# Token rows for the expert sort widened to a named row length, in SBUF, in the arenas and in the DRAM sort buffer

A Trainium2 kernel in raw Bass, reviewed for correctness before it was run.

## The reference

~~~python
import numpy as np
import jax
import jax.numpy as jnp
def _softmax(x, axis=-1):
    return jax.nn.softmax(x, axis=axis)
def _gelu(x):
    return jax.nn.gelu(x, approximate=True)
def _silu(x):
    return jax.nn.silu(x)
def _sigmoid(x):
    return jax.nn.sigmoid(x)
def _layernorm(x, axis=-1, eps=1e-05):
    m = jnp.mean(x, axis=axis, keepdims=True)
    v = jnp.var(x, axis=axis, keepdims=True)
    return (x - m) / jnp.sqrt(v + eps)
def _scatter_add(tgt, idx, src, axis=0):
    return tgt.at[idx].add(src)
def _segment_sum(src, seg, n):
    return jax.ops.segment_sum(src, seg, n)
kernel_name = 'mk_xattn_ffn_d1_seqx_r8_e67ccd'
def setup_inputs(seed: int=0):
    np.random.seed(seed)
    _w = jnp.asarray
    def _rec_inputs():
        import jax
        import jax.numpy as jnp
        _rk = jax.random.key(seed)
        x = 6.313e-05 + 0.9998 * jax.random.normal(jax.random.fold_in(_rk, 1), (4, 512, 128), jnp.float32)
        _lenS = 512 - jax.random.randint(jax.random.fold_in(_rk, 7), (4,), 0, max(1, 512 // 4) + 1, jnp.int32)
        _lenS2 = 77 - jax.random.randint(jax.random.fold_in(_rk, 8), (4,), 0, max(1, 77 // 4) + 1, jnp.int32)
        _ctx_1024P = jax.random.normal(jax.random.fold_in(_rk, 11), (4, 16, 128), jnp.float32)
        _ctx_1024c = jax.random.dirichlet(jax.random.fold_in(_rk, 511), 0.3 * jnp.ones((16,), jnp.float32), (4, 77))
        _ctx_1024t = jnp.einsum('bsk,bkd->bsd', _ctx_1024c, _ctx_1024P)
        _ctx_1024t = _ctx_1024t * jax.lax.rsqrt(jnp.mean(jnp.square(_ctx_1024t)) + 1e-12) * 0.953939
        ctx_1024 = -0.000214406 + 1.00034 * (_ctx_1024t + 0.3 * jax.random.normal(jax.random.fold_in(_rk, 611), (4, 77, 128), jnp.float32))
        return (x, ctx_1024)
    x, ctx_1024 = _rec_inputs()
    def _L0_xattn_setup():
        import jax, jax.numpy as jnp
        import numpy as np
        from jax import lax
        BIG = jnp.float32(1e+30)
        def _pairwise_euclidean(a, b):
            aa = jnp.sum(a * a, axis=-1)[:, None]
            bb = jnp.sum(b * b, axis=-1)[None, :]
            ab = a @ b.T
            return jnp.sqrt(jnp.maximum(aa + bb - 2.0 * ab, 0.0))
        def _dtw_cost(D):
            row0 = jnp.cumsum(D[0])
            def row_step(prev_row, d_row):
                first = d_row[0] + prev_row[0]
                def col_step(left, inp):
                    d_ij, up, diag = inp
                    r = d_ij + jnp.minimum(jnp.minimum(up, left), diag)
                    return (r, r)
                _, rest = lax.scan(col_step, first, (d_row[1:], prev_row[1:], prev_row[:-1]))
                row = jnp.concatenate([first[None], rest])
                return (row, row)
            _, rows = lax.scan(row_step, row0, D[1:])
            return jnp.concatenate([row0[None], rows], axis=0)
        def _backtrack(R, T1, T2):
            L = T1 + T2 - 1
            def step(carry, _):
                i, j, done = carry
                valid = jnp.logical_not(done)
                cd = jnp.where((i > 0) & (j > 0), R[jnp.maximum(i - 1, 0), jnp.maximum(j - 1, 0)], BIG)
                cu = jnp.where(i > 0, R[jnp.maximum(i - 1, 0), j], BIG)
                cl = jnp.where(j > 0, R[i, jnp.maximum(j - 1, 0)], BIG)
                choice = jnp.argmin(jnp.stack([cd, cu, cl]))
                ni = jnp.where(choice <= 1, i - 1, i)
                nj = jnp.where((choice == 0) | (choice == 2), j - 1, j)
                at_origin = (i == 0) & (j == 0)
                ni = jnp.where(at_origin, 0, ni)
                nj = jnp.where(at_origin, 0, nj)
                return ((ni, nj, done | at_origin), (i, j, valid))
            init = (jnp.int32(T1 - 1), jnp.int32(T2 - 1), jnp.bool_(False))
            _, (i_idx, j_idx, valid) = lax.scan(step, init, None, length=L)
            return (i_idx, j_idx, valid)
        def _align_one(small, large):
            T_small, d = small.shape
            T_large = large.shape[0]
            D = _pairwise_euclidean(small, large)
            R = _dtw_cost(D)
            i_idx, j_idx, valid = _backtrack(R, T_small, T_large)
            contrib = small[i_idx] * valid[:, None].astype(small.dtype)
            expanded = jnp.zeros((T_large, d), dtype=small.dtype).at[j_idx].add(contrib)
            return expanded
        key = jax.random.key(seed)
        k1, k2 = jax.random.split(key)
        teacher = jax.random.normal(k1, (16, 50, 128), dtype=jnp.float32)
        student = jax.random.normal(k2, (16, 75, 128), dtype=jnp.float32)
        return {'teacher_features': teacher, 'student_features': student}
    _L0_xattn_all = _L0_xattn_setup()
    _L0_xattn_in = {k: v for k, v in _L0_xattn_all.items() if k in ()}
    del _L0_xattn_all
    def _L0_ffn_setup():
        import jax, jax.numpy as jnp
        import numpy as np
        H = 128
        I = 4 * H
        E = 8
        K = 2
        B, S = (2, 128)
        STD = 0.02 / np.sqrt(H)
        key = jax.random.key(seed)
        ks = jax.random.split(key, 8)
        x = jax.random.normal(ks[0], (B, S, H), dtype=jnp.float32)
        gate_w = jax.random.normal(ks[1], (H, E), dtype=jnp.float32) * STD
        bias = jnp.zeros((E,), dtype=jnp.float32)
        up_w = jax.random.normal(ks[2], (E, H, I), dtype=jnp.float32) * STD
        up_b = jnp.zeros((E, I), dtype=jnp.float32)
        down_w = jax.random.normal(ks[3], (E, I, H), dtype=jnp.float32) * STD
        down_b = jnp.zeros((E, H), dtype=jnp.float32)
        sw_up = jax.random.normal(ks[4], (H, I), dtype=jnp.float32) * STD
        sb_up = jnp.zeros((I,), dtype=jnp.float32)
        sw_down = jax.random.normal(ks[5], (I, H), dtype=jnp.float32) * STD
        sb_down = jnp.zeros((H,), dtype=jnp.float32)
        return {'x': x, 'gate_w': gate_w, 'bias': bias, 'up_w': up_w, 'up_b': up_b, 'down_w': down_w, 'down_b': down_b, 'sw_up': sw_up, 'sb_up': sb_up, 'sw_down': sw_down, 'sb_down': sb_down}
    _L0_ffn_all = _L0_ffn_setup()
    _L0_ffn_in = {k: v for k, v in _L0_ffn_all.items() if k in ('gate_w', 'bias', 'up_w', 'up_b', 'down_w', 'down_b', 'sw_up', 'sb_up', 'sw_down', 'sb_down')}
    del _L0_ffn_all
    return {'x': x, 'ctx_1024': ctx_1024, 'L0_ffn_gate_w': _L0_ffn_in['gate_w'], 'L0_ffn_bias': _L0_ffn_in['bias'], 'L0_ffn_up_w': _L0_ffn_in['up_w'], 'L0_ffn_up_b': _L0_ffn_in['up_b'], 'L0_ffn_down_w': _L0_ffn_in['down_w'], 'L0_ffn_down_b': _L0_ffn_in['down_b'], 'L0_ffn_sw_up': _L0_ffn_in['sw_up'], 'L0_ffn_sb_up': _L0_ffn_in['sb_up'], 'L0_ffn_sw_down': _L0_ffn_in['sw_down'], 'L0_ffn_sb_down': _L0_ffn_in['sb_down']}
def reference(x, ctx_1024, L0_ffn_gate_w, L0_ffn_bias, L0_ffn_up_w, L0_ffn_up_b, L0_ffn_down_w, L0_ffn_down_b, L0_ffn_sw_up, L0_ffn_sb_up, L0_ffn_sw_down, L0_ffn_sb_down):
    import jax
    import jax.numpy as jnp
    def _L0_xattn_ref(teacher_features, student_features):
        import jax, jax.numpy as jnp
        import numpy as np
        from jax import lax
        BIG = jnp.float32(1e+30)
        def _pairwise_euclidean(a, b):
            aa = jnp.sum(a * a, axis=-1)[:, None]
            bb = jnp.sum(b * b, axis=-1)[None, :]
            ab = a @ b.T
            return jnp.sqrt(jnp.maximum(aa + bb - 2.0 * ab, 0.0))
        def _dtw_cost(D):
            row0 = jnp.cumsum(D[0])
            def row_step(prev_row, d_row):
                first = d_row[0] + prev_row[0]
                def col_step(left, inp):
                    d_ij, up, diag = inp
                    r = d_ij + jnp.minimum(jnp.minimum(up, left), diag)
                    return (r, r)
                _, rest = lax.scan(col_step, first, (d_row[1:], prev_row[1:], prev_row[:-1]))
                row = jnp.concatenate([first[None], rest])
                return (row, row)
            _, rows = lax.scan(row_step, row0, D[1:])
            return jnp.concatenate([row0[None], rows], axis=0)
        def _backtrack(R, T1, T2):
            L = T1 + T2 - 1
            def step(carry, _):
                i, j, done = carry
                valid = jnp.logical_not(done)
                cd = jnp.where((i > 0) & (j > 0), R[jnp.maximum(i - 1, 0), jnp.maximum(j - 1, 0)], BIG)
                cu = jnp.where(i > 0, R[jnp.maximum(i - 1, 0), j], BIG)
                cl = jnp.where(j > 0, R[i, jnp.maximum(j - 1, 0)], BIG)
                choice = jnp.argmin(jnp.stack([cd, cu, cl]))
                ni = jnp.where(choice <= 1, i - 1, i)
                nj = jnp.where((choice == 0) | (choice == 2), j - 1, j)
                at_origin = (i == 0) & (j == 0)
                ni = jnp.where(at_origin, 0, ni)
                nj = jnp.where(at_origin, 0, nj)
                return ((ni, nj, done | at_origin), (i, j, valid))
            init = (jnp.int32(T1 - 1), jnp.int32(T2 - 1), jnp.bool_(False))
            _, (i_idx, j_idx, valid) = lax.scan(step, init, None, length=L)
            return (i_idx, j_idx, valid)
        def _align_one(small, large):
            T_small, d = small.shape
            T_large = large.shape[0]
            D = _pairwise_euclidean(small, large)
            R = _dtw_cost(D)
            i_idx, j_idx, valid = _backtrack(R, T_small, T_large)
            contrib = small[i_idx] * valid[:, None].astype(small.dtype)
            expanded = jnp.zeros((T_large, d), dtype=small.dtype).at[j_idx].add(contrib)
            return expanded
        return jax.vmap(_align_one)(teacher_features, student_features)
    def _L0_ffn_ref(x, gate_w, bias, up_w, up_b, down_w, down_b, sw_up, sb_up, sw_down, sb_down):
        import jax, jax.numpy as jnp
        import numpy as np
        H = 128
        I = 4 * H
        E = 8
        K = 2
        B, S = (2, 128)
        STD = 0.02 / np.sqrt(H)
        b, s, h = x.shape
        xf = x.reshape(-1, h)
        T = xf.shape[0]
        scores = jax.nn.sigmoid(xf @ gate_w + bias)
        top_scores, top_idx = jax.lax.top_k(scores, K)
        top_scores = top_scores / (jnp.sum(top_scores, axis=-1, keepdims=True) + 1e-06)
        w = jnp.zeros((T, E), dtype=xf.dtype).at[jnp.arange(T)[:, None], top_idx].add(top_scores)
        up = jnp.einsum('th,ehi->tei', xf, up_w) + up_b
        hact = jax.nn.gelu(up, approximate=False)
        eo = jnp.einsum('tei,eih->teh', hact, down_w) + down_b
        combined = jnp.einsum('teh,te->th', eo * 0.1, w)
        shared = (jax.nn.gelu(xf @ sw_up + sb_up, approximate=False) @ sw_down + sb_down) * 0.1
        out = (shared + combined).reshape(b, s, h)
        out = out / (jnp.max(jnp.abs(out), axis=-1, keepdims=True) + 1e-06)
        return out
    x = x + _L0_xattn_ref(ctx_1024, _layernorm(x, axis=-1))
    x = x + _L0_ffn_ref(_layernorm(x, axis=-1), L0_ffn_gate_w, L0_ffn_bias, L0_ffn_up_w, L0_ffn_up_b, L0_ffn_down_w, L0_ffn_down_b, L0_ffn_sw_up, L0_ffn_sb_up, L0_ffn_sw_down, L0_ffn_sb_down)
    return x
_drawn_inputs = setup_inputs
def setup_inputs(seed=0):
    import zlib
    import numpy as np
    out = dict(_drawn_inputs(seed))
    spreads = {'L0_ffn_bias': (0.0, 0.1),
     'L0_ffn_up_b': (0.0, 0.8),
     'L0_ffn_down_b': (0.0, 0.1),
     'L0_ffn_sb_up': (0.0, 0.8),
     'L0_ffn_sb_down': (0.0, 0.1)}
    factors = {'L0_ffn_up_w': 8.0, 'L0_ffn_down_w': 8.0, 'L0_ffn_sw_up': 8.0, 'L0_ffn_sw_down': 8.0}
    for name, (base, spread) in spreads.items():
        noise = np.random.default_rng([zlib.crc32(name.encode()), seed]).standard_normal(out[name].shape)
        drawn = base * np.exp(spread * noise) if base else spread * noise
        out[name] = jnp.asarray(drawn.astype(out[name].dtype))
    for name, factor in factors.items():
        out[name] = (out[name] * factor).astype(out[name].dtype)
    return out
~~~

## The kernel before

This version passed the check below.

Parts that the change does not touch are left out, as marked.

~~~python
from contextlib import ExitStack
import concourse.bass as bass
from concourse import mybir
F32 = mybir.dt.float32
F16 = mybir.dt.float16
U32 = mybir.dt.uint32
ALU = mybir.AluOpType
ACT = mybir.ActivationFunctionType
AX_X = mybir.AxisListType.X
P = 128
B, S, H = 4, 512, 128
SMALL = 77
TILES = B * S // P
TPB = S // P
BLOCKS = 16
W = S // BLOCKS
STEPS = SMALL + BLOCKS - 1
LANES = B * BLOCKS
DIST_BOUNDS = 0, 4, 16, 40, STEPS
BPT = BLOCKS // TPB
PATH_BOUNDS = STEPS, 64, 40, 16, *range(BPT * (TPB - 1), -1, -BPT)
PAIRS = 2 * (W + 1)
POOL_TILES = 0, 2, 2, 1
DVE_TILES = 1, 2, 2, 3
PAD = BLOCKS - 1
PITCH = B * S
DRAM_ROWS = SMALL + 2 * PAD + (B - 1) * BLOCKS
BIG = 1e30
EPS = 1e-5
E, TOP = 8, 2
I = 4 * H
NCH = I // P
SLOTS = 2
S_SLOTS = 3
S_LAG = NCH + 2
UNROLL = 4
HALVES = 2
ET = 2 * P
PARTS = ET // P
TILES_EACH = B * S // ET
EXPERT_TILES = (TOP * B * S + E * (ET - 1)) // ET
LOADED_TILES = -(-EXPERT_TILES // SLOTS) * SLOTS
ROUNDS = LOADED_TILES // SLOTS
WSCALE = 256.0
OUT_SCALE = 0.1
def build(nc, x, ctx_in, gate_w, gate_b, up_w, up_b, down_w, down_b, sw_up, sb_up, sw_down, sb_down, out):
    with ExitStack() as stack:
        def sb(name, shape, dt=F32):
            return stack.enter_context(nc.sbuf_tensor(name, shape, dt))
        def sem(name):
            return stack.enter_context(nc.semaphore(name))
        banks = [stack.enter_context(nc.psum_tensor(f"bank{i}", [P, 512], F32)) for i in range(8)]
        arena_a = sb("arena_a", [P, STEPS * (W + 1)])
        arena_b = sb("arena_b", [P, max((STEPS + 1) * (W + 1), S_SLOTS * NCH * S // 2)])
        arena_c = sb("arena_c", [P, STEPS * (W + 1)])
        arena_d = sb("arena_d", [P, STEPS * PAIRS])
        dsk = arena_a[0:LANES, :].rearrange("l (s w) -> l s w", w=W + 1)
        cost = arena_b[0:LANES, 0:(STEPS + 1) * (W + 1)].rearrange(
            "l (s w) -> l s w", w=W + 1)
        best = arena_c[0:LANES, :].rearrange("l (s w) -> l s w", w=W + 1)
        arena_f = sb("arena_f", [P, STEPS * PAIRS])
        arena_g = sb("arena_g", [P, (STEPS + 1) * PAIRS])
        goes_on = arena_d[0:LANES, :].rearrange("l (s c) -> l s c", c=PAIRS)
        leaves = arena_f[0:LANES, :].rearrange("l (s c) -> l s c", c=PAIRS)
        path = arena_g[0:LANES, :].rearrange("l (s c) -> l s c", c=PAIRS)
        path_cells = arena_b[0:LANES, 0:STEPS * W].rearrange("l (s w) -> l s w", w=W)
        inflow = sb("inflow", [LANES, PAIRS])
        edge = sb("edge", [LANES, 2])
        ends = sb("ends", [LANES, 2, B])
        end_lane = sb("end_lane", [LANES, 2])
        big = sb("big", [PAD, S])
        x_sb = sb("x_sb", [P, TILES, H])
        ctx_sb = sb("ctx_sb", [SMALL, B, H])
        ident = sb("ident", [P, P])
        ones = sb("ones", [P, SMALL])
        scale_up = sb("scale_up", [P, P])
        minus_one = sb("minus_one", [P, P], F16)
        eps = sb("eps", [P, 1])
        stats = sb("stats", [P, TILES, 6])
        mv = sb("mv", [P, TILES, 2])
        sd = sb("sd", [P, TILES])
        rstd = sb("rstd", [P, TILES])
        shift = sb("shift", [P, TILES])
        row_and_place = sb("row_and_place", [P, TILES, H + 2])
        y = row_and_place[:, :, 0:H]
        yT = arena_f[:, 0:B * S].rearrange("p (b s) -> p b s", s=S)
        ysqT = arena_f[:, B * S:2 * B * S].rearrange("p (b s) -> p b s", s=S)
        ctxm2T = sb("ctxm2T", [P, B, SMALL])
        ctxsq = sb("ctxsq", [SMALL, H])
        aa = sb("aa", [SMALL, B])
        dist = sb("dist", [SMALL, B, S])
        path_rows = dist
        x2 = sb("x2", [P, TILES, H])
        is_up = arena_g[0:LANES, 0:STEPS * W].rearrange("l (s w) -> l s w", w=W)
        stage = sb("stage", [P, 2, I])
        up_hi = sb("up_hi", [P, (E + 1) * I], F16)
        up_lo = sb("up_lo", [P, (E + 1) * I], F16)
        down_hi = sb("down_hi", [P, (E + 1) * I], F16)
        down_lo = sb("down_lo", [P, (E + 1) * I], F16)
        gate_ld = sb("gate_ld", [P, E])
        gate_hi = sb("gate_hi", [P, E], F16)
        gate_lo = sb("gate_lo", [P, E], F16)
        gate_b_sb = sb("gate_b_sb", [P, E])
        bias_ld = sb("bias_ld", [(E + 1) * NCH, P])
        up_bias = sb("up_bias", [P, E + 1, NCH])
        tile_bias = sb("tile_bias", [P, EXPERT_TILES, NCH])
        down_b_all = sb("down_b_all", [E + 1, H])
        same_token = sb("same_token", [P, TILES, E])
        logits = sb("logits", [P, TILES, E])
        score = sb("score", [P, TILES, E])
        score2 = sb("score2", [P, TILES, E])
        top = sb("top", [P, TOP, TILES])
        is_top = sb("is_top", [P, TILES, E])
        met = sb("met", [P, TILES, E])
        pick = sb("pick", [P, TOP, TILES, E])
        picked = sb("picked", [P, TILES, E], F16)
        denom = sb("denom", [P, TILES])
        part = sb("part", [P, TOP, TILES, E])
        gates = sb("gates", [P, TILES, E + 1])
        not_earlier = sb("not_earlier", [P, P], F16)
        ones16 = sb("ones16", [P, P], F16)
        carry_on = sb("carry_on", [P, E, TILES])
        thresholds = sb("thresholds", [P, TILES_EACH])
        tile_no = sb("tile_no", [P, EXPERT_TILES])
        running = sb("running", [P, E, TILES])
        offset = sb("offset", [P, E, TILES])
        exceeds = sb("exceeds", [P, E, TILES_EACH])
        tiles_of = sb("tiles_of", [P, E])
        tiles_upto = sb("tiles_upto", [P, E])
        tiles_before = sb("tiles_before", [P, E])
        place = sb("place", [P, TILES, E])
        slot = sb("slot", [P, TOP * TILES], U32)
        past = sb("past", [P, EXPERT_TILES, E])
        started = sb("started", [P, EXPERT_TILES, E])
        tile_expert_f = sb("tile_expert_f", [1, EXPERT_TILES])
        tile_expert = sb("tile_expert", [1, EXPERT_TILES], U32)
        yT_hi = arena_a[:, 0:TILES * P // 2].bitcast(F16)
        yT_lo = arena_a[:, TILES * P // 2:TILES * P].bitcast(F16)
        by_token = arena_b[:, 0:TILES * H], arena_c[:, 0:TILES * H]
        acc = arena_d[:, 0:TILES * H]
        gatesT = ysqT[0:E + 1, :, :].rearrange("e b s -> e (b s)")
        def within(arena, start, shape, dt=F32):
            n = 1
            for m in shape:
                n *= m
            n = n // 2 if dt == F16 else n
            view = arena[:, start:start + n]
            view = view.bitcast(F16) if dt == F16 else view
            names = " ".join("abc"[:len(shape)])
            sizes = dict(zip("abc", shape))
            return view.rearrange(f"p ({names}) -> p {names}", **sizes), start + n
        x_flat = x_sb[:].rearrange("p n d -> p (n d)")
        total, at = within(x_flat, 0, (2, TPB, H))
        result, at = within(x_flat, at, (2, TPB, H))
        hid, at = within(arena_f, 0, (SLOTS, HALVES, I * PARTS // HALVES))
        hid_hi, at = within(arena_d, TILES * H, (SLOTS, HALVES, I * PARTS // HALVES), F16)
        shared_hi, _ = within(arena_b, 0, (S_SLOTS, NCH, S), F16)
        y_row, at = within(arena_d, at, (SLOTS, PARTS, H))
        xT_hi, at = within(arena_d, at, (SLOTS, ET), F16)
        xT_lo, at = within(arena_a, TILES * P, (SLOTS, ET), F16)
        hid_lo, at = within(arena_g, 0, (SLOTS, HALVES, I * PARTS // HALVES), F16)
        shared_g, at = within(arena_g, at, (2, S))
        shared_lo, at = within(arena_g, at, (S_SLOTS, NCH, S), F16)
        x_row, at = within(arena_g, at, (SLOTS, PARTS, H + 2))
        row_and_place2, at = within(arena_c, 0, (TILES, H + 2))
        weight = row_and_place[:, :, H + 1], row_and_place2[:, :, H + 1]
        padding = sb("padding", [P, H + 2])
        result_weight = sb("result_weight", [P, EXPERT_TILES * PARTS])
        result_place = sb("result_place", [P, EXPERT_TILES * PARTS], U32)
        peak = sb("peak", [P, B, TPB])
        peak_eps = sb("peak_eps", [P, B, TPB])
        inv_peak = sb("inv_peak", [P, B, TPB])
        dist_dram = nc.dram_tensor("dist_dram", (DRAM_ROWS, PITCH), F32, kind="Internal")
        path_dram = nc.dram_tensor("path_dram", (DRAM_ROWS, PITCH), F32, kind="Internal")
        sorted_dram = nc.dram_tensor("sorted_dram", (LOADED_TILES * ET, H + 2), F32, kind="Internal")
        expert_dram = nc.dram_tensor("expert_dram", (TOP * B * S, H), F32, kind="Internal")
        x_in = [sem(f"x_in{b}") for b in range(B)]
        ctx_ld = sem("ctx_ld")
        small_ld = sem("small_ld")
        stage_ld = [sem(f"stage_ld{i}") for i in range(2)]
        const_ready = sem("const_ready")
        pads_ready = sem("pads_ready")
        big_ready = sem("big_ready")
        ffn_const_ready = sem("ffn_const_ready")
        pool_step = sem("pool_step")
        stats_ready = sem("stats_ready")
        var_ready = sem("var_ready")
        sd_ready = sem("sd_ready")
        rstd_ready = sem("rstd_ready")
        y_ready = sem("y_ready")
        yT_in_psum = sem("yT_in_psum")
        yT_ready = sem("yT_ready")
        ctxT_in_psum = sem("ctxT_in_psum")
        ctxT_ready = sem("ctxT_ready")
        aa_ready = sem("aa_ready")
        d2_in_psum = sem("d2_in_psum")
        d2_ready = sem("d2_ready")
        dist_ready = sem("dist_ready")
        pad_out = sem("pad_out")
        dist_out = sem("dist_out")
        dsk_in = [sem(f"dsk_in{k}") for k in range(len(DIST_BOUNDS) - 1)]
        lanes_ready = sem("lanes_ready")
        inputs_ready = sem("inputs_ready")
        back_inputs_ready = sem("back_inputs_ready")
        cost_ready = sem("cost_ready")
        cells_ready = sem("cells_ready")
        marks_ready = sem("marks_ready")
        last_mask = sem("last_mask")
        compared = sem("compared")
        path_ready = sem("path_ready")
        path_out = [sem(f"path_out{k}") for k in range(len(PATH_BOUNDS) - 1)]
        rows_in = [sem(f"rows_in{g}") for g in range(TPB)]
        added_in_psum = sem("added_in_psum")
        x2_ready = sem("x2_ready")
        scaled_ready = sem("scaled_ready")
        split_const_ready = sem("split_const_ready")
        rest_in_psum = sem("rest_in_psum")
        halves_hi = sem("halves_hi")
        halves_lo = sem("halves_lo")
        small_hi = sem("small_hi")
        biasT_in_psum = sem("biasT_in_psum")
        up_bias_ready = sem("up_bias_ready")
        tile_bias_ready = sem("tile_bias_ready")
        weights_ready = sem("weights_ready")
        stats2_ready = sem("stats2_ready")
        var2_ready = sem("var2_ready")
        sd2_ready = sem("sd2_ready")
        rstd2_ready = sem("rstd2_ready")
        shift_ready = sem("shift_ready")
        y2_by_dve = sem("y2_by_dve")
        y2_ready = sem("y2_ready")
        y2T_in_psum = sem("y2T_in_psum")
        y2T_hi_ready = sem("y2T_hi_ready")
        y2T_lo_ready = sem("y2T_lo_ready")
        logits_in_psum = sem("logits_in_psum")
        logits_ready = sem("logits_ready")
        score_ready = sem("score_ready")
        route = sem("route")
        aside_ready = sem("aside_ready")
        picked_ready = sem("picked_ready")
        ranks_in_psum = sem("ranks_in_psum")
        gates_ready = sem("gates_ready")
        gatesT_in_psum = sem("gatesT_in_psum")
        gatesT_ready = sem("gatesT_ready")
        slots_ready = sem("slots_ready")
        table_ready = sem("table_ready")
        zeroed = sem("zeroed")
        scattered = sem("scattered")
        second_rows = sem("second_rows")
        place_kept = sem("place_kept")
        x_row_in = [sem(f"x_row_in{k}") for k in range(SLOTS)]
        xT_in_psum = sem("xT_in_psum")
        xT_hi_ready = sem("xT_hi_ready")
        xT_ready = sem("xT_ready")
        up_done = sem("up_done")
        gelu_done = sem("gelu_done")
        hid_hi_ready = sem("hid_hi_ready")
        hid_ready = sem("hid_ready")
        y_done = sem("y_done")
        y_row_ready = sem("y_row_ready")
        y_row_out = [sem(f"y_row_out{k}") for k in range(SLOTS)]
        s_up_done = sem("s_up_done")
        s_gelu_done = sem("s_gelu_done")
        s_hi_ready = sem("s_hi_ready")
        s_hid_ready = sem("s_hid_ready")
        s_down_done = sem("s_down_done")
        acc_ready = sem("acc_ready")
        by_token_in = [sem(f"by_token_in{b}") for b in range(B)]
        pair_ready = sem("pair_ready")
        tail = sem("tail")
        total_ready = sem("total_ready")
        peak_ready = sem("peak_ready")
        result_ready = sem("result_ready")
        scaled_by_act = sem("scaled_by_act")
        result_by_pool = sem("result_by_pool")
        out_done = [sem(f"out_done{i}") for i in range(2)]
        x_tiles = x.rearrange("b (n p) d -> b p n d", p=P)
        out_tiles = out.rearrange("b (n p) d -> b p n d", p=P)
        UP_BANK = 0
        XT_BANKS = 4, 7
        S_DOWN_BANKS = 7, 5
        S_UP_BANKS = 6, 3
        Y_BANKS = 5, 6
        SPLIT_BANKS = 5, 6
        def batch_tiles(b):
            return slice(b * TPB, (b + 1) * TPB)
        def group_tiles(g):
            return slice(TPB - 1 - g, TILES, TPB)
        def group_list(g):
            return list(range(TPB - 1 - g, TILES, TPB))
        def skewed(dram, s0, s1):
            return bass.AP(tensor=dram, offset=(PAD + s0 - (BLOCKS - 1)) * PITCH + B * S - W,
                           ap=[[PITCH - W, LANES], [PITCH, s1 - s0], [1, W]])
        def matrix_rows(dram, r0, r1, b0=0, b1=B, c0=0, c1=S):
            return bass.AP(tensor=dram, offset=(PAD + r0 + BLOCKS * b0) * PITCH + (B - 1 - b0) * S + c0,
                           ap=[[PITCH, r1 - r0], [BLOCKS * PITCH - S, b1 - b0], [1, c1 - c0]])
        def tiles_of_yT(v, g):
            return v.rearrange("p (t c) -> p t c", c=P)[:, group_tiles(g), :]
        def mask_views(s0, s1):
            odd, even = slice(2 * W + 1, 1, -2), slice(2 * W, 0, -2)
            return goes_on[:, s0:s1, odd], leaves[:, s0:s1, even], leaves[:, s0:s1, odd]
        block = stack.enter_context(nc.Block())
        @block.sync
        def _(sp):
            for b in range(B):
                sp.dma_start(x_sb[:, batch_tiles(b), :], x_tiles[b]).then_inc(x_in[b], 16)
            sp.wait_ge(big_ready, 1)
            for r0 in (-PAD, SMALL):
                sp.dma_start(matrix_rows(dist_dram, r0, r0 + PAD), big[:].unsqueeze(1).to_broadcast([PAD, B, S])
                             ).then_inc(pad_out, 16)
            for b in range(B):
                sp.wait_ge(dist_ready, b + 1)
                sp.dma_start(matrix_rows(dist_dram, 0, SMALL, b, b + 1), dist[:, b:b + 1, :]).then_inc(dist_out, 16)
            sp.wait_ge(pad_out, 16 * 2)
            sp.wait_ge(dist_out, 16 * B)
            for k, (s0, s1) in enumerate(zip(DIST_BOUNDS, DIST_BOUNDS[1:])):
                sp.dma_start(dsk[:, s0:s1, 1:W + 1], skewed(dist_dram, s0, s1)).then_inc(dsk_in[k], 16)
            sp.dma_start(bias_ld[0:E * NCH, :], up_b.rearrange("e (c p) -> (e c) p", p=P)).then_inc(small_ld, 16)
            sp.dma_start(bias_ld[E * NCH:(E + 1) * NCH, :], sb_up.rearrange("(c p) -> c p", p=P)
                         ).then_inc(small_ld, 16)
            sp.dma_start(gate_ld[:], gate_w).then_inc(small_ld, 16)
            sp.dma_start(gate_b_sb[:], gate_b.partition_broadcast(P)).then_inc(small_ld, 16)
            sp.dma_start(down_b_all[0:E, :], down_b).then_inc(small_ld, 16)
            sp.dma_start(down_b_all[E:E + 1, :], sb_down.rearrange("(a d) -> a d", a=1)).then_inc(small_ld, 16)
            sp.wait_ge(ffn_const_ready, 1)
            pads = sorted_dram.ap().rearrange("(j p) d -> p j d", p=P)
            sp.dma_start(pads, padding[:].unsqueeze(1).to_broadcast([P, LOADED_TILES * PARTS, H + 2])
                         ).then_inc(zeroed, 16)
            for e in range(E + 1):
                for m in range(2):
                    n = 2 * e + m
                    if n >= 2:
                        sp.wait_ge(halves_lo, n - 1)
                    if m == 0:
                        sp.dma_start(stage[:, 0, :], up_w[e] if e < E else sw_up).then_inc(stage_ld[0], 16)
                    else:
                        src = down_w[e] if e < E else sw_down
                        sp.dma_start(stage[:, 1, :].rearrange("p (c d) -> p c d", d=H),
                                     src.rearrange("(c p) d -> p c d", p=P)).then_inc(stage_ld[1], 16)
            for k, (s1, s0) in enumerate(zip(PATH_BOUNDS, PATH_BOUNDS[1:])):
                if s0 % BPT == 0 and s0 // BPT < TPB:
                    n = s0 // BPT
                    for piece in path_out[0 if n == TPB - 1 else k:k + 1]:
                        sp.wait_ge(piece, 16)
                    cols = slice(n * P, (n + 1) * P)
                    sp.dma_start(path_rows[:, :, cols], matrix_rows(path_dram, 0, SMALL, c0=cols.start, c1=cols.stop)
                                 ).then_inc(rows_in[TPB - 1 - n], 16)
            def load(j, k):
                rows = sorted_dram.ap()[bass.ds(j * ET, ET), :].rearrange("(n p) d -> p n d", p=P)
                sp.dma_start(x_row[:, k], rows).then_inc(x_row_in[k], 16)
            sp.wait_ge(scattered, 16 * TOP * TILES)
            for k in range(SLOTS):
                load(k, k)
            with sp.Fori(0, ROUNDS - 1) as i:
                for k in range(SLOTS):
                    sp.wait_ge(xT_in_psum, i * SLOTS + (k + 1))
                    sp.wait_ge(place_kept, i * SLOTS + (k + 1))
                    load(i * SLOTS + (k + SLOTS), k)
            for k in range(SLOTS):
                sp.wait_ge(y_row_out[k], 16 * PARTS * len(range(k, EXPERT_TILES, SLOTS)))
            for b in range(B):
                for k in range(TOP):
                    first = k * B * S + b * S
                    sp.dma_start(by_token[k][:, b * S:(b + 1) * S].rearrange("p (n d) -> p n d", d=H),
                                 expert_dram.ap()[first:first + S, :].rearrange("(n p) d -> p n d", p=P)
                                 ).then_inc(by_token_in[b], 16)
            for b in range(B):
                sp.wait_ge(result_ready, b + 1)
                if sum(POOL_TILES[:b + 1]):
                    sp.wait_ge(result_by_pool, sum(POOL_TILES[:b + 1]))
                sp.dma_start(out_tiles[b], result[:, b % 2, :, :]).then_inc(out_done[b % 2], 16)
            for i in range(2):
                sp.wait_ge(out_done[i], 16 * B // 2)
        @block.gpsimd
        def _(pool):
            pool.memset(ident[:], 0.0).then_inc(pool_step, 1)
            pool.memset(ones[:], 1.0)
            pool.memset(eps[:], EPS)
            pool.wait_ge(pool_step, 1)
            pool.affine_select(out=ident[:], in_=ident[:], compare_op=ALU.not_equal, fill=1.0, base=0,
                               pattern=[[-1, P]], channel_multiplier=1).then_inc(const_ready, 1)
            pool.memset(big[:], BIG).then_inc(big_ready, 1)
            pool.memset(best[:, :, 0], BIG)
            pool.memset(cost[:, 0, :], BIG)
            pool.memset(ends[:], 0.0).then_inc(pool_step, 1)
            pool.wait_ge(pool_step, 2)
            for e in range(2):
                last = pool.affine_select(out=ends[:, e, :], in_=ends[:, e, :], compare_op=ALU.not_equal, fill=1.0,
                                          base=(e - 1) * (BLOCKS - 1), pattern=[[-BLOCKS, B]], channel_multiplier=1)
            last.then_inc(pads_ready, 1)
            pool.memset(goes_on[:, :, 2::2], 1.0)
            pool.memset(path[:, STEPS, :], 0.0)
            pool.memset(inflow[:], 0.0)
            pool.memset(goes_on[:, STEPS - 1, 1:2], 0.0).then_inc(marks_ready, 1)
            pool.memset(same_token[:], 1.0)
            pool.memset(gates[:, :, E], WSCALE)
            pool.memset(padding[:], 0.0)
            pool.memset(not_earlier[:], 0.0)
            pool.memset(scale_up[:], 0.0)
            pool.memset(minus_one[:], 0.0)
            pool.memset(ones16[:], 1.0)
            pool.memset(carry_on[:], 1.0)
            pool.iota(thresholds[:], pattern=[[ET, TILES_EACH]], base=0, channel_multiplier=0,
                      allow_small_or_imprecise_dtypes=True)
            pool.iota(row_and_place[:, :, H], pattern=[[P, TILES]], base=0, channel_multiplier=1,
                      allow_small_or_imprecise_dtypes=True)
            pool.iota(tile_no[:], pattern=[[1, EXPERT_TILES]], base=0, channel_multiplier=0,
                      allow_small_or_imprecise_dtypes=True).then_inc(pool_step, 1)
            pool.wait_ge(pool_step, 3)
            pool.memset(carry_on[:, :, 0], 0.0)
            pool.memset(same_token[:, :, 0], 0.0)
            pool.memset(padding[:, H:H + 1], float(TOP * B * S))
            pool.affine_select(out=not_earlier[:], in_=not_earlier[:], compare_op=ALU.is_ge, fill=-1.0, base=-1,
                               pattern=[[1, P]], channel_multiplier=-1).then_inc(ffn_const_ready, 1)
            pool.affine_select(out=scale_up[:], in_=scale_up[:], compare_op=ALU.not_equal, fill=WSCALE, base=0,
                               pattern=[[-1, P]], channel_multiplier=1)
            pool.affine_select(out=minus_one[:], in_=minus_one[:], compare_op=ALU.not_equal, fill=-1.0, base=0,
                               pattern=[[-1, P]], channel_multiplier=1).then_inc(split_const_ready, 1)
            pool.wait_ge(compared, 1)
            pool.memset(leaves[:, :, 0], 0.0)
            pool.memset(leaves[:, STEPS - 1, 1:2], 0.0).then_inc(marks_ready, 1)
            pool.wait_ge(small_hi, 1)
            pool.tensor_tensor(gate_lo[:], gate_ld[:], gate_hi[:], ALU.subtract).then_inc(weights_ready, 1)
            pool.wait_ge(marks_ready, 4)
            pool.iota(row_and_place2[:, :, H], pattern=[[P, TILES]], base=B * S, channel_multiplier=1,
                      allow_small_or_imprecise_dtypes=True).then_inc(second_rows, 1)
            for g in range(TPB):
                pool.wait_ge(y2_ready, g + 1)
                pool.wait_ge(y2_by_dve, sum(DVE_TILES[:g + 1]))
                pool.tensor_copy(row_and_place2[:, group_tiles(g), 0:H], y[:, group_tiles(g), :]
                                 ).then_inc(second_rows, 1)
            pool.wait_ge(zeroed, 16)
            for k, src in enumerate((row_and_place, row_and_place2)):
                pool.wait_ge(slots_ready, k + 1)
                if k:
                    pool.wait_ge(second_rows, 1 + B)
                for t in range(TILES):
                    pool.indirect_dma_start(
                        out=sorted_dram.ap(), in_=src[:, t, :], in_offset=None,
                        out_offset=bass.IndirectOffsetOnAxis(ap=slot[:, k * TILES + t:k * TILES + t + 1], axis=0)
                    ).then_inc(scattered, 16)
            def keep_place(j):
                pool.wait_ge(x_row_in[j % SLOTS], 16 * (j // SLOTS + 1))
                pool.tensor_copy(result_weight[:, j * PARTS:(j + 1) * PARTS], x_row[:, j % SLOTS, :, H + 1])
                pool.tensor_copy(result_place[:, j * PARTS:(j + 1) * PARTS], x_row[:, j % SLOTS, :, H]
                                 ).then_inc(place_kept, 1)
            ahead = 2 * SLOTS
            for j in range(ahead):
                keep_place(j)
            for j in range(EXPERT_TILES):
                if j + ahead < EXPERT_TILES:
                    keep_place(j + ahead)
                pool.wait_ge(place_kept, j + 1)
                pool.wait_ge(y_row_ready, j + 1)
                for n in range(PARTS):
                    place_of = result_place[:, j * PARTS + n:j * PARTS + n + 1]
                    pool.indirect_dma_start(
                        out=expert_dram.ap(), in_=y_row[:, j % SLOTS, n, :], in_offset=None,
                        out_offset=bass.IndirectOffsetOnAxis(ap=place_of, axis=0),
                        bounds_check=TOP * B * S - 1, oob_is_err=False
                    ).then_inc(y_row_out[j % SLOTS], 16)
            for b in range(B):
# ... lines 463 to 474 left out
        def _(act):
# ... lines 476 to 545 left out
            def x_high(j, k):
                act.wait_ge(xT_in_psum, j + 1)
                act.activation(xT_hi[:, k, :], banks[XT_BANKS[k]][:, 0:ET], ACT.Copy).then_inc(xT_hi_ready, 1)
            def gelu(j, k, first=False):
                for m in range(HALVES):
# ... lines 551 to 553 left out
                    for q in range(NCH // HALVES):
                        cols = slice(q * ET, (q + 1) * ET)
                        bias = tile_bias[:, bass.ds(j, 1), m * (NCH // HALVES) + q]
                        last = act.activation(hid[:, k, m, cols], banks[UP_BANK + HALVES * k + m][:, cols], ACT.Gelu,
                                              bias=bias, scale=1.0 / WSCALE)
                    last.then_inc(gelu_done, 1)
            def y_copy(j, k, i, first=False):
                act.wait_ge(y_done, j + 1)
                if not first:
                    act.wait_ge(y_row_out[k], i * (16 * PARTS))
                for n in range(PARTS):
                    last = act.activation(y_row[:, k, n], banks[Y_BANKS[k]][:, n * H:(n + 1) * H], ACT.Copy,
                                          scale=result_weight[:, bass.ds(j * PARTS + n, 1)])
                last.then_inc(y_row_ready, 1)
            shared()
# ... lines 569 to 578 left out
            with act.Fori(2, ROUNDS - 1) as i:
                for k in range(SLOTS):
# ... lines 581 to 583 left out
                    x_high(j + SLOTS, k)
            for j in range(LOADED_TILES - SLOTS, EXPERT_TILES + SLOTS):
                if j == EXPERT_TILES:
                    act.wait_ge(place_kept, EXPERT_TILES)
# ... lines 588 to 599 left out
        def _(pe):
# ... lines 601 to 705 left out
            def turn(j, k, r):
                pe.wait_ge(x_row_in[k], (r + 1) * 16)
                for n in range(PARTS):
                    mm = pe.transpose(banks[XT_BANKS[k]][:, n * P:(n + 1) * P], x_row[:, k, n, 0:H], ident[:])
                mm.then_inc(xT_in_psum, 1)
            def up(j, k):
# ... lines 712 to 714 left out
                for m in range(HALVES):
                    for q in range(NCH // HALVES):
                        c = m * (NCH // HALVES) + q
                        o = banks[UP_BANK + HALVES * k + m][:, q * ET:(q + 1) * ET]
                        w = bass.ds(e * I + c * P, P)
                        mm = three_passes(o, up_hi[:, w], up_lo[:, w], xT_hi[:, k, :], xT_lo[:, k, :], True, True)
                    mm.then_inc(up_done, 1)
            def down(j, k):
                e = pe.snap(expert_reg[k], min_val=0, max_val=E - 1)
                pe.wait_ge(hid_ready, j * HALVES + HALVES)
                for n in range(PARTS):
                    for c in range(NCH):
                        w = bass.ds(e * I + c * P, P)
                        m, q = c // (NCH // HALVES), c % (NCH // HALVES)
                        h = slice(q * ET + n * P, q * ET + (n + 1) * P)
                        mm = three_passes(banks[Y_BANKS[k]][:, n * H:(n + 1) * H], hid_hi[:, k, m, h], hid_lo[:, k, m, h],
                                          down_hi[:, w], down_lo[:, w], c == 0, c == NCH - 1)
# ... lines 732 to 737 left out
            for k in range(SLOTS):
                up(k, k)
                turn(SLOTS + k, k, 1)
            with pe.Fori(0, (LOADED_TILES - 2 * SLOTS) // UNROLL) as i:
                for u in range(UNROLL):
                    j, k = i * UNROLL + (SLOTS + u), u % SLOTS
                    down(j - SLOTS, k)
                    up(j, k)
                    turn(j + SLOTS, k, i * (UNROLL // SLOTS) + (2 + u // SLOTS))
            for j in range(LOADED_TILES - SLOTS, EXPERT_TILES + SLOTS):
                down(j - SLOTS, j % SLOTS)
                if j < EXPERT_TILES:
                    up(j, j % SLOTS)
        @block.vector
        def _(dve):
# ... lines 753 to 822 left out
            for n, s in enumerate(reversed(range(STEPS))):
# ... lines 824 to 827 left out
                if n:
                    dve.tensor_tensor(inflow[:].rearrange("l (k t) -> l k t", t=2),
                                      path[:, s + 1, 0::2].unsqueeze(2).to_broadcast([LANES, W + 1, 2]),
                                      leaves[:, s + 1, :].rearrange("l (k t) -> l k t", t=2), ALU.mult
                                      ).then_inc(back_inputs_ready, 1)
# ... lines 833 to 857 left out
            def per_tile(v):
                return v.unsqueeze(2).to_broadcast([P, TILES, E])
            def per_expert(v):
                return v.unsqueeze(1).to_broadcast([P, TILES, E])
            def each_tile(v, n=TILES):
                return v.unsqueeze(2).to_broadcast([P, E, n])
            steps = [0]
            def routed(ins, meanwhile=None):
# ... lines 866 to 890 left out
            routed(dve.tensor_tensor(exceeds[:], each_tile(running[:, :, TILES - 1], TILES_EACH),
                                     thresholds[:].unsqueeze(1).to_broadcast([P, E, TILES_EACH]), ALU.is_gt),
                   lambda: dve.tensor_tensor(weight[1], top[:, 1, :], denom[:], ALU.mult))
            routed(dve.tensor_reduce(tiles_of[:], exceeds[:], AX_X, ALU.add),
# ... lines 895 to 898 left out
            dve.wait_ge(aside_ready, 1)
            routed(dve.scalar_tensor_tensor(place[:].rearrange("p n e -> p e n"), each_tile(tiles_before[:]), float(ET),
                                            offset[:], ALU.mult, ALU.add))
            routed(dve.tensor_tensor(part[:, 0], pick[:, 0], place[:], ALU.mult),
# ... lines 903 to 914 left out
            def every_tile(v):
                return v.unsqueeze(1).to_broadcast([P, EXPERT_TILES, E])
            tile_nos = tile_no[:].unsqueeze(2).to_broadcast([P, EXPERT_TILES, E])
            routed(dve.tensor_tensor(past[:], every_tile(tiles_upto[:]), tile_nos, ALU.is_le))
            routed(dve.tensor_reduce(tile_expert_f[:], past[0:1], AX_X, ALU.add))
# ... lines 920 to 944 left out
            def x_low(j, k):
                dve.wait_ge(xT_hi_ready, j + 1)
                dve.tensor_tensor(xT_lo[:, k, :], banks[XT_BANKS[k]][:, 0:ET], xT_hi[:, k, :], ALU.subtract
                                  ).then_inc(xT_ready, 1)
            def hidden_halves(j, k, first=False):
# ... lines 950 to 963 left out
            with dve.Fori(1, ROUNDS - 1) as i:
                for k in range(SLOTS):
                    hidden_halves(i * SLOTS + k, k)
                    x_low(i * SLOTS + (k + SLOTS), k)
            for j in range(LOADED_TILES - SLOTS, EXPERT_TILES):
                hidden_halves(j, j % SLOTS)
            def add_shared(b):
# ... lines 971 to 1000 left out
_INS = ["x", "ctx_1024"] + ["L0_ffn_" + n for n in ("gate_w", "bias", "up_w", "up_b", "down_w", "down_b",
                                                   "sw_up", "sb_up", "sw_down", "sb_down")]
def kernel(**inputs):
# ... lines 1004 to 1008 left out
    for name in _INS:
        a = np.ascontiguousarray(inputs[name])
        arrays[f"in_{name}"] = a
        args.append(nc.dram_tensor(f"in_{name}", a.shape, mybir.dt.from_np(a.dtype), kind="ExternalInput").ap())
    args.append(nc.dram_tensor("out_0", (B, S, H), F32, kind="ExternalOutput").ap())
# ... lines 1014 to 1017 left out
~~~

## The change

Each token row that the kernel scatters into expert order carries H features, its place and its gate weight. The change gives that row a named length, `ROW = H + 16`, so a row is 576 bytes (a multiple of 64) instead of 520 and rows in `sorted_dram` start on even boundaries. Every buffer that holds such rows (`row_and_place`, `row_and_place2`, `x_row`, `padding`, `sorted_dram`) takes the new length. The place stays in column H and the weight in column H + 1, so the readers stay as they are.

~~~diff
--- before.py
+++ after.py
@@ -25,8 +25,9 @@
 PAD = BLOCKS - 1
 PITCH = B * S
 DRAM_ROWS = SMALL + 2 * PAD + (B - 1) * BLOCKS
 BIG = 1e30
+ROW = H + 16
 EPS = 1e-5
 E, TOP = 8, 2
 I = 4 * H
 NCH = I // P
@@ -80,9 +81,9 @@
         mv = sb("mv", [P, TILES, 2])
         sd = sb("sd", [P, TILES])
         rstd = sb("rstd", [P, TILES])
         shift = sb("shift", [P, TILES])
-        row_and_place = sb("row_and_place", [P, TILES, H + 2])
+        row_and_place = sb("row_and_place", [P, TILES, ROW])
         y = row_and_place[:, :, 0:H]
         yT = arena_f[:, 0:B * S].rearrange("p (b s) -> p b s", s=S)
         ysqT = arena_f[:, B * S:2 * B * S].rearrange("p (b s) -> p b s", s=S)
         ctxm2T = sb("ctxm2T", [P, B, SMALL])
@@ -160,20 +161,20 @@
         xT_lo, at = within(arena_a, TILES * P, (SLOTS, ET), F16)
         hid_lo, at = within(arena_g, 0, (SLOTS, HALVES, I * PARTS // HALVES), F16)
         shared_g, at = within(arena_g, at, (2, S))
         shared_lo, at = within(arena_g, at, (S_SLOTS, NCH, S), F16)
-        x_row, at = within(arena_g, at, (SLOTS, PARTS, H + 2))
-        row_and_place2, at = within(arena_c, 0, (TILES, H + 2))
+        x_row, at = within(arena_g, at, (SLOTS, PARTS, ROW))
+        row_and_place2, at = within(arena_c, 0, (TILES, ROW))
         weight = row_and_place[:, :, H + 1], row_and_place2[:, :, H + 1]
-        padding = sb("padding", [P, H + 2])
+        padding = sb("padding", [P, ROW])
         result_weight = sb("result_weight", [P, EXPERT_TILES * PARTS])
         result_place = sb("result_place", [P, EXPERT_TILES * PARTS], U32)
         peak = sb("peak", [P, B, TPB])
         peak_eps = sb("peak_eps", [P, B, TPB])
         inv_peak = sb("inv_peak", [P, B, TPB])
         dist_dram = nc.dram_tensor("dist_dram", (DRAM_ROWS, PITCH), F32, kind="Internal")
         path_dram = nc.dram_tensor("path_dram", (DRAM_ROWS, PITCH), F32, kind="Internal")
-        sorted_dram = nc.dram_tensor("sorted_dram", (LOADED_TILES * ET, H + 2), F32, kind="Internal")
+        sorted_dram = nc.dram_tensor("sorted_dram", (LOADED_TILES * ET, ROW), F32, kind="Internal")
         expert_dram = nc.dram_tensor("expert_dram", (TOP * B * S, H), F32, kind="Internal")
         x_in = [sem(f"x_in{b}") for b in range(B)]
         ctx_ld = sem("ctx_ld")
         small_ld = sem("small_ld")
@@ -323,9 +324,9 @@
             sp.dma_start(down_b_all[0:E, :], down_b).then_inc(small_ld, 16)
             sp.dma_start(down_b_all[E:E + 1, :], sb_down.rearrange("(a d) -> a d", a=1)).then_inc(small_ld, 16)
             sp.wait_ge(ffn_const_ready, 1)
             pads = sorted_dram.ap().rearrange("(j p) d -> p j d", p=P)
-            sp.dma_start(pads, padding[:].unsqueeze(1).to_broadcast([P, LOADED_TILES * PARTS, H + 2])
+            sp.dma_start(pads, padding[:].unsqueeze(1).to_broadcast([P, LOADED_TILES * PARTS, ROW])
                          ).then_inc(zeroed, 16)
             for e in range(E + 1):
                 for m in range(2):
                     n = 2 * e + m
~~~

## The check

The check is the build for the chip, then a run in the instruction-level simulator with its race detector on. The run must end, and the outputs must be finite and agree with the reference within bounds. The ways it can end:

A. it passes
B. a data race: two accesses to the same memory (SBUF, PSUM or DRAM) that nothing orders, a PSUM bank conflict among them
C. a semaphore race: a wait that different increments can meet, or an increment or clear that is not ordered with a wait and can change what the wait sees
D. deadlock or hang: instructions wait on each other for ever, whether the build finds the cycle, the simulator stops, or the run times out
E. NaN or inf turns up in an output or on the way
F. wrong values: finite, but they differ from the reference by more than the check allows
G. a read of memory that was never written or still holds another tile's data, or an access out of bounds
H. the build refuses the kernel: no space, an operand or instruction that the hardware rules do not allow, or a check of the builder such as low-precision accumulation
I. the chip stops the program with an error

## The review, before the run

**Space.** The visible tensors come to about 206.7 kB per partition after the change. Of that, `row_and_place` adds 16·14·4 = 896 bytes and `padding` adds 56. The Trainium skill's SBUF page gives about 208 KiB (212,992 bytes) usable, so rounding still leaves a few kB.

**arena_g.**
- It holds 93·66 = 6138 floats.
- `hid_lo` ends at 1024, `shared_g` at 2048 and `shared_lo` at 5120.
- `x_row` now takes 2·2·144 = 576 and ends at 5696, where it used to end at 5640. Nothing is placed after it.
- The 56 new floats lie over late steps of `path`. The loads into `x_row` follow `sp.wait_ge(scattered, 16 * TOP * TILES)`, which is downstream of the whole path, x2 and routing chain.

**arena_c.**
- It holds 92·33 = 3036 floats. `row_and_place2` ends at 16·144 = 2304, where it used to end at 2080.
- The new span covers steps 63 to 69 of `best`. Pool writes `row_and_place2` there only after `pool.wait_ge(marks_ready, 4)`. Two of those four increments come from code not shown. They already had to cover the lower steps of `best`.
- `by_token[1]` reuses arena_c, but its loads follow the waits on `scattered` and on `y_row_out`.

**Shapes and addresses.**
- `sorted_dram` is (6144, 144). Pads, loads and scatters all derive from its AP, so the row stride is 144 everywhere.
- The broadcast in the pad DMA matches: [128, 48, 144] on both sides.
- `padding` is memset in full, and then column H gets 4096. Padding rows are therefore defined across all 144 columns and are still dropped by `bounds_check=TOP * B * S - 1`.
- Each load fills [P, 2, 144] of `x_row[:, k]` from 256 rows.
- No use of the old `H + 2` length is visible after the change.

**Semaphores.** No increment or wait changed:
- `scattered` still gets 32 increments of 16.
- `zeroed` gets 16.
- `second_rows` gets 1 + 4.
- `place_kept` gets 23, and `x_row_in` gets 16 per load.

**Least trusted: columns H + 2 to H + 15 of the source rows.**
- `row_and_place` is written in columns 0:H (y), H (iota) and H + 1 (weight). No shown line writes the other 14 columns, and the change adds no memset for them.
- `row_and_place2` has the same gap. On partitions 0 to 63 its tail holds old `best` values, ordered before the scatter through `slots_ready`. On partitions 64 to 127 it has probably never been written.
- The scatter uses `in_=src[:, t, :]`, which now reads all 144 columns. It carries NaN fill into `sorted_dram`, and the loads carry it on into `x_row`.

**Does that NaN reach arithmetic?**
- The PE transpose takes `x_row[:, k, n, 0:H]`.
- `keep_place` takes columns `H + 1` and `H`.
- `y` is `row_and_place[:, :, 0:H]`, and Pool's copy takes `y[:, group_tiles(g), :]`.
- No shown reader touches the tail, and the tail is not in any matmul contraction. Results therefore stay finite and bit-equal to before.

The open question is whether the simulator objects to the copy itself. If it rejects NaN in a DMA source, the first `row_and_place` scatter fails. The stated behaviour is that unwritten memory is filled with NaN and that outputs must be finite. A plain copy whose tail nobody consumes satisfies both. A memset of `row_and_place[:, :, H + 2:]` and of its twin would remove the doubt.

**Races.** The wider scatter source adds only bytes nobody writes concurrently. The weight writes at column H + 1 are still released by `slots_ready`. `load` rewrites `x_row[:, k]` only after `xT_in_psum` and `place_kept`, which cover all of its readers.

**Numerics.** Unchanged.

Chances: A 0.47, B 0.04, C 0.01, D 0.01, E 0.16, F 0.02, G 0.26, H 0.02, I 0.01.

Forecast: A

## The result

The version read memory that it had not written, or went out of bounds.

~~~text
RuntimeError: Attempt to read data for sbuf tensor row_and_place (id: 29) accessed memory that's partially uninitialized
~~~

## The repair

A later version passed the same check. Against the failing version:

~~~diff
--- before.py
+++ after.py
@@ -390,18 +390,19 @@
                                           base=(e - 1) * (BLOCKS - 1), pattern=[[-BLOCKS, B]], channel_multiplier=1)
             last.then_inc(pads_ready, 1)
             pool.memset(goes_on[:, :, 2::2], 1.0)
             pool.memset(path[:, STEPS, :], 0.0)
             pool.memset(inflow[:], 0.0)
             pool.memset(goes_on[:, STEPS - 1, 1:2], 0.0).then_inc(marks_ready, 1)
             pool.memset(same_token[:], 1.0)
             pool.memset(gates[:, :, E], WSCALE)
             pool.memset(padding[:], 0.0)
+            pool.memset(row_and_place[:, :, H + 2:ROW], 0.0)
             pool.memset(not_earlier[:], 0.0)
             pool.memset(scale_up[:], 0.0)
             pool.memset(minus_one[:], 0.0)
             pool.memset(ones16[:], 1.0)
             pool.memset(carry_on[:], 1.0)
             pool.iota(thresholds[:], pattern=[[ET, TILES_EACH]], base=0, channel_multiplier=0,
                       allow_small_or_imprecise_dtypes=True)
             pool.iota(row_and_place[:, :, H], pattern=[[P, TILES]], base=0, channel_multiplier=1,
                       allow_small_or_imprecise_dtypes=True)
@@ -417,18 +418,19 @@
                                pattern=[[-1, P]], channel_multiplier=1)
             pool.affine_select(out=minus_one[:], in_=minus_one[:], compare_op=ALU.not_equal, fill=-1.0, base=0,
                                pattern=[[-1, P]], channel_multiplier=1).then_inc(split_const_ready, 1)
             pool.wait_ge(compared, 1)
             pool.memset(leaves[:, :, 0], 0.0)
             pool.memset(leaves[:, STEPS - 1, 1:2], 0.0).then_inc(marks_ready, 1)
             pool.wait_ge(small_hi, 1)
             pool.tensor_tensor(gate_lo[:], gate_ld[:], gate_hi[:], ALU.subtract).then_inc(weights_ready, 1)
             pool.wait_ge(marks_ready, 4)
+            pool.memset(row_and_place2[:, :, H + 2:ROW], 0.0)
             pool.iota(row_and_place2[:, :, H], pattern=[[P, TILES]], base=B * S, channel_multiplier=1,
                       allow_small_or_imprecise_dtypes=True).then_inc(second_rows, 1)
             for g in range(TPB):
                 pool.wait_ge(y2_ready, g + 1)
                 pool.wait_ge(y2_by_dve, sum(DVE_TILES[:g + 1]))
                 pool.tensor_copy(row_and_place2[:, group_tiles(g), 0:H], y[:, group_tiles(g), :]
                                  ).then_inc(second_rows, 1)
             pool.wait_ge(zeroed, 16)
             for k, src in enumerate((row_and_place, row_and_place2)):
~~~

## Which parts matter

Each of these was run through the same check:

- only the part of the repair at lines 399 to 399 (from `pool.memset(not_earlier[:], 0.0)`) of the failing version: read memory that it had not written, or went out of bounds ("RuntimeError: Attempt to read data for sbuf tensor arena_c (id: 8) accessed memory that's partially uninitialized")
- only the part of the repair at lines 426 to 426 (from `pool.iota(row_and_place2[:, :, H], pattern=[[P, TILES]], base=B * S, c`) of the failing version: read memory that it had not written, or went out of bounds, as before

## Why

**The fault.** The change widens `row_and_place` to `[P, TILES, ROW]`, with `ROW = H + 16` = 144 floats per row. It widens `row_and_place2` in `arena_c` the same way. It adds no writer for the new columns.

The code shown gives three ways to write a row of `row_and_place` (the instructions that write `y` and `weight[0]` are among the lines left out):
- columns `0:H`, through the view `y = row_and_place[:, :, 0:H]`;
- column `H`, by the iota on `row_and_place[:, :, H]`;
- column `H + 1`, through `weight`.

That is 130 columns of 144. The other 14 are unwritten in all 16 tiles, 224 floats per partition.

**How the message comes about.** Pool's scatter takes `in_=src[:, t, :]`, which is the whole row. Before the change the whole row was 130 columns and all of them were written. After it, one scatter reads 128 × 144 floats, of which 128 × 14 = 1792 were never written. The simulator refuses that read: "accessed memory that's partially uninitialized". In code order the pass over `row_and_place` comes first, and this is the tensor the message names. Nothing has to compute with the tail; the copy alone is enough.

**The second source has the same gap.** `row_and_place2` is a view of `arena_c`, so a fault there is reported under `arena_c`. Its shown writers are again column `H`, columns `0:H` (the Pool copy of `y`) and column `H + 1`. `best` also lies in `arena_c`, but only on `arena_c[0:LANES, :]`, that is partitions 0 to 63. On partitions 64 to 127 no shown line writes the tail before the scatter; the `by_token[1]` loads, which cover part of it, come later.

**What the runs decide.**
- With only `pool.memset(row_and_place[:, :, H + 2:ROW], 0.0)`, the first message disappears and the same refusal names `arena_c`. The first source was cured and the second was still short.
- With only `pool.memset(row_and_place2[:, :, H + 2:ROW], 0.0)`, the check fails as before.
- With both, the check passes. Both lines are needed, one per source, and the repair contains nothing else.

**Ordering of the new writes.** The first memset stands before the `tile_no` iota, which makes the third increment of `pool_step`, and Pool then waits with `pool.wait_ge(pool_step, 3)`. The second stands after `pool.wait_ge(marks_ready, 4)`, which already guarded the reuse of `arena_c`. It precedes the iota that increments `second_rows`, and Pool waits for `1 + B` on that semaphore before the second set of scatters. The run with both memsets raised no race.

**Cure or silence.** The memsets make the read legal, because every byte the scatter reads now has a writer. They change no value that the shown code uses. The transpose reads `x_row[:, k, n, 0:H]`, and `keep_place` reads columns `H` and `H + 1`.

**Lines that have nothing to do with it.** `padding` needed no repair, because `pool.memset(padding[:], 0.0)` covers the tensor at any width. The widened `sorted_dram` and `x_row` are filled by whole-row DMAs.

**What is not settled.** The messages name tensors, not the instruction, the tile or the partitions. That the scatter is the reader follows from the code shown. For `arena_c`, the unwritten bytes on partitions 64 to 127 are an inference, and lines left out could write others. Scattering only columns `0:H + 2` into the wider rows would also avoid the read, if the DMA accepts that form; not run.

## On a chip

Probably harmless on a chip: the scatter would copy whatever bits lie in the 14 tail columns into `sorted_dram` and `x_row`, and no shown reader takes columns past `H + 1`. This rests on the code shown only; no chip run and no skill page cited here settles it.

## The review in hindsight

The review found the exact place. It listed "columns H + 2 to H + 15 of the source rows" as least trusted, named both sources, quoted `in_=src[:, t, :]` and proposed the two memsets that became the repair. It then forecast A, with G at 0.26.

The step that went wrong is "A plain copy whose tail nobody consumes satisfies both." It assumed that an unwritten read is judged only by whether the NaN fill reaches arithmetic or an output. It left the real question, "whether the simulator objects to the copy itself", open and then settled it without any line of code.

The code gave a plain count: 130 columns written, 144 read by one DMA. That is a read of memory never written, whoever uses the result. Tracing the consumers could speak to NaN or wrong values, but it could not close this suspicion.

The remarks on space, arena extents and semaphore counts agree with the run of the repaired version, which passed with the same layout. The remark that partitions 64 to 127 of `arena_c` had "probably never been written" fits the second message.

## What to carry to other kernels

When a change pads a row, list the writers of the new columns for every buffer that holds such rows, then find each transfer that takes the whole row. The check's simulator refuses a DMA that copies unwritten bytes at the read, even if nothing later uses them. Repair every source: here curing one buffer only moved the message to the next, which appeared under the name of the arena behind the view. A memset over the whole tensor, as for `padding`, follows a new width by itself, while writers of named columns do not.
